# A change to a kernel

A Trainium2 kernel in Tile for eight cores. Each change is traced through the code before it is run; then its result is given, and at the end why.

## The inputs

From the reference program:

~~~python
kernel_name = 'mk_sandwich_d1_jaxref_r4_da796e'
~~~

The reference program's inputs, by name, type and shape, before any split over the cores:

~~~text
L0_attn_x: bfloat16 [8, 512, 512]
L0_attn_w_attn: bfloat16 [512, 1536]
L0_attn_b_attn: bfloat16 [1536]
L0_attn_w_proj: bfloat16 [512, 512]
L0_attn_b_proj: bfloat16 [512]
L0_ffn_w_fc: bfloat16 [2048, 512]
L0_ffn_w_proj: bfloat16 [512, 2048]
~~~

## The kernel

This version passes the check below.

~~~python
from contextlib import ExitStack
from concourse import mybir, bass
from concourse.libnrt import PhysicalAddress, get_dma_mask_from_physical, logical_to_physical_core_id
BF = mybir.dt.bfloat16
F32 = mybir.dt.float32
I32 = mybir.dt.int32
ACT = mybir.ActivationFunctionType
ALU = mybir.AluOpType
AX = mybir.AxisListType
ET = mybir.EngineType
T, E, H, HD, F = 512, 512, 16, 32, 2048
NT = T // 128
NE = E // 128
BUSY = (ET.PE, ET.Activation, ET.DVE, ET.Pool)
GROUPS = [list(range(8))]
ROOT_E = 22.625
V_SCALE = ROOT_E / E ** 0.5
def input_shard_spec():
    a = ("core_a", "core_b", "hbm")
    return {
        "L0_attn_x": (a, None, None),
        "L0_ffn_w_fc": (a, None),
        "L0_ffn_w_proj": (None, a),
    }
def kernel(tc, ins, outs):
    nc = tc.nc
    out = outs[0]
    V, S, G, PE = nc.vector, nc.scalar, nc.gpsimd, nc.tensor
    with ExitStack() as es:
        sb = es.enter_context(tc.sbuf_pool(name="sb", bufs=1))
        wk = es.enter_context(tc.sbuf_pool(name="wk", bufs=3))
        ps = es.enter_context(tc.psum_pool(name="ps", bufs=1))
        xin = ins["L0_attn_x"][0].rearrange("(i p) e -> p i e", p=128)
        wa = ins["L0_attn_w_attn"].rearrange("(c p) (w e) -> p c w e", p=128, w=3)
        x = [sb.tile([128, E], BF, name=f"x{i}") for i in range(NT)]
        wqk = [sb.tile([128, NE, 2, 256], BF, name=f"wqk{k}") for k in range(2)]
        wfc = sb.tile([128, 2, E], BF, name="wfc")
        wpj = sb.tile([128, NE, 256], BF, name="wpj")
        wv = sb.tile([128, NE, E], BF, name="wv")
        wo = sb.tile([128, NE, E], BF, name="wo")
        nc.sync.dma_start(out=x[0][:], in_=xin[:, 0, :])
        nc.scalar.dma_start(out=x[1][:], in_=xin[:, 1, :])
        nc.sync.dma_start(out=wqk[0][:, :, 0, :], in_=wa[:, :, 0, 0:256])
        nc.scalar.dma_start(out=wqk[0][:, :, 1, :], in_=wa[:, :, 1, 0:256])
        nc.sync.dma_start(out=wfc[:], in_=ins["L0_ffn_w_fc"].rearrange("(q p) d -> p q d", p=128))
        nc.sync.dma_start(out=wpj[:], in_=ins["L0_ffn_w_proj"].rearrange("(c p) h -> p c h", p=128))
        nc.sync.dma_start(out=wv[:], in_=wa[:, :, 2, :])
        nc.sync.dma_start(out=x[2][:], in_=xin[:, 2, :])
        nc.sync.dma_start(out=x[3][:], in_=xin[:, 3, :])
        nc.sync.dma_start(out=wqk[1][:, :, 0, :], in_=wa[:, :, 0, 256:512])
        nc.sync.dma_start(out=wqk[1][:, :, 1, :], in_=wa[:, :, 1, 256:512])
        nc.sync.dma_start(out=wo[:], in_=ins["L0_attn_w_proj"].rearrange("(c p) e -> p c e", p=128))
        ba = ins["L0_attn_b_attn"]
        bv = sb.tile([128, E], BF, name="bv")
        bqk_r = sb.tile([8, 128], BF, name="bqk_r")
        bo = sb.tile([1, E], BF, name="bo")
        es.enter_context(tc.manual_schedule(engines={ET.PE, ET.Activation, ET.DVE, ET.Pool}))
        wsrc = sb.tile([128, 512], BF, name="wsrc")
        V.memset(wsrc[:], 0.0)
        ident = sb.tile([128, 128], BF, name="ident")
        G.memset(ident[:], 0.0)
        G.affine_select(ident[:], ident[:], [[-1, 128]], ALU.not_equal, 1.0, base=0, channel_multiplier=1)
        nhalf = sb.tile([128, 8], F32, name="nhalf")
        G.memset(nhalf[:], -0.5)
        G.dma_start(out=bqk_r[:], in_=ba[0:1024].rearrange("(g p) -> g p", p=128))
        ones_f = sb.tile([128, 128], F32, name="ones_f")
        ones_b = sb.tile([128, 128], BF, name="ones_b")
        vaug = sb.tile([128, NT, H, HD + 1], BF, name="vaug")
        hT = [sb.tile([128, 16, 128], BF, name=f"hT{j}") for j in range(NT)]
        warm = ps.tile([128, 512], F32, name="warm", tag="mm", bufs=2)
        for _ in range(10):
            PE.matmul(warm[:], lhsT=wsrc[:, 0:128], rhs=wsrc[:], start=True, stop=True)
        def rsqrt(dst, src):
            G.tensor_tensor(dst, src, nhalf[:, 0:src.shape[-1]], ALU.pow)
        def transpose4(src4):
            t = ps.tile([128, 4, 128], BF, name="tp", tag="av", bufs=2)
            for c in range(4):
                PE.transpose(t[:, c, :], src4(c), ident[:])
            return t
        xnT = sb.tile([128, NE, T], BF, name="xnT")
        mv = sb.tile([128, NT, 2], F32, name="mv1")
        ve = sb.tile([128, NT], F32, name="ve1")
        r1 = [sb.tile([128, 1], F32, name=f"r1_{k}") for k in range(NT)]
        sums = sb.tile([128, 2], F32, name="sums")
        junk = sb.tile([128, 1024], BF, name="junk")
        xn = {}
        def ln_stats(i):
            st = wk.tile([128, 6], F32, name="st")
            V.bn_stats(st[:], x[i][:])
            V.bn_aggr(mv[:, i, :], st[:])
            V.tensor_scalar(ve[:, i:i + 1], mv[:, i, 1:2], 1e-5, None, ALU.add)
            rsqrt(r1[i][:], ve[:, i:i + 1])
        def ln_stats_act(i):
            S.activation(junk[:, 0:E], x[i][:], ACT.Copy, accum_out=sums[:, 0:1])
            S.activation(junk[:, 0:E], x[i][:], ACT.Square, accum_out=sums[:, 1:2])
        def ln_stats_act2(i):
            V.tensor_scalar(mv[:, i, 0:1], sums[:, 0:1], 1.0 / E, None, ALU.mult)
            m2 = wk.tile([128, 1], F32, name="m2")
            V.scalar_tensor_tensor(m2[:], mv[:, i, 0:1], 1.0, mv[:, i, 0:1], ALU.mult, ALU.mult)
            V.tensor_scalar(mv[:, i, 1:2], sums[:, 1:2], 1.0 / E, 1e-5, ALU.mult, ALU.add)
            V.tensor_tensor(ve[:, i:i + 1], mv[:, i, 1:2], m2[:], ALU.subtract)
            rsqrt(r1[i][:], ve[:, i:i + 1])
        def ln_apply(i):
            xn[i] = wk.tile([128, E], BF, name="xn", bufs=4)
            V.tensor_scalar(xn[i][:], x[i][:], mv[:, i, 0:1], r1[i][:], ALU.subtract, ALU.mult)
        def x_T(i, copy):
            t = transpose4(lambda c: xn[i][:, c * 128:(c + 1) * 128])
            copy(xnT[:, :, i * 128:(i + 1) * 128], t[:])
        def v_proj(i):
            p = ps.tile([128, E], F32, name="mm", tag="mm", bufs=2)
            for c in range(NE):
                PE.matmul(p[:], lhsT=xnT[:, c, i * 128:(i + 1) * 128], rhs=wv[:, c, :], start=c == 0, stop=c == NE - 1)
            V.scalar_tensor_tensor(vaug[:, i, :, 0:HD], p[:].rearrange("p (h d) -> p h d", d=HD), V_SCALE,
                                   bv[:].rearrange("p (h d) -> p h d", d=HD), ALU.mult, ALU.add)
        asum = sb.tile([128, 2], F32, name="asum")
        every_s = sb.tile([128, 8, 2], F32, name="every_s")
        bqk = sb.tile([128, 4, 2], F32, name="bqk")
        w1r = sb.tile([128, NE, 256], BF, name="w1r")
        w2r = sb.tile([128, 2, E], BF, name="w2r")
        ln_stats_act(1)
        ln_stats(0)
        ln_stats_act2(1)
        ln_apply(0)
        ln_apply(1)
        G.dma_start(out=bv[:], in_=ba[1024:1536].partition_broadcast(128))
        G.dma_start(out=bo[:], in_=ins["L0_attn_b_proj"][:].rearrange("(o e) -> o e", o=1))
        G.memset(vaug[:, :, :, HD:HD + 1], ROOT_E)
        G.memset(ones_f[:], 1.0)
        G.memset(ones_b[:], 1.0)
        x_T(0, S.copy)
        x_T(1, S.copy)
        tb = ps.tile([128, 8], BF, name="tb", tag="mm", bufs=2)
        PE.transpose(tb[:], bqk_r[:], ident[0:8, 0:8])
        V.tensor_copy(bqk[:], tb[:].rearrange("p (w g) -> p g w", w=2))
        S.activation(junk[:], wfc[:].rearrange("p c o -> p (c o)"), ACT.Abs, accum_out=asum[:, 0:1])
        S.activation(junk[:], wpj[:].rearrange("p c o -> p (c o)"), ACT.Abs, accum_out=asum[:, 1:2])
        with tc.collective(replica_groups=GROUPS, shared_outs=[every_s[:]], sems=1) as cc:
            cc.remote_dma_broadcast_einops(every_s[:], asum[:], remote_sem=cc.sems[0], repeat="R p f -> S p R f")
            cc.wait_inc(cc.sems[0], 16, acquire=[every_s[:]])
        qk = [sb.tile([128, 4, 2, 256], BF, name=f"qk{k}") for k in range(2)]
        O = [sb.tile([128, 2, E], BF, name=f"O{j}") for j in range(2)]
        ri_all = sb.tile([128, 16, 2, 2], F32, name="ri_all")
        def qk_proj(half, g):
            p = ps.tile([128, 2, 256], F32, name="mm", tag="mm", bufs=2)
            for which in range(2):
                w = wqk[g // 2][:, :, which, (g % 2) * 128:(g % 2 + 1) * 128]
                for c in range(NE):
                    PE.matmul(p[:, which, :], lhsT=w[:, c, :], rhs=xnT[:, c, half * 256:half * 256 + 256], start=c == 0, stop=c == NE - 1)
            V.tensor_tensor(qk[half][:, g], p[:], bqk[:, g, :].unsqueeze(2).to_broadcast([128, 2, 256]), ALU.add)
        class Unit:
            def __init__(self, g, pr, half):
                self.g, self.pr, self.half = g, pr, half
                self.q0 = half * 256
                tiles = [(i, max(self.q0, i * 128)) for i in range(2 * half + 2)]
                self.chunks = [tiles] if half == 0 else [tiles[0:2], tiles[2:4]]
                self.pt = {}
            def scores(self, n):
                g, pr, q0 = self.g, self.pr, self.q0
                ch = self.chunks[n]
                sc = ps.tile([128, 2, 512], F32, name="sc", tag="sc", bufs=2)
                p = wk.tile([128, 2, 512], BF, name="pt", bufs=6)
                off = 0
                for i, t0 in ch:
                    w = q0 + 256 - t0
                    for hh in range(2):
                        a = 32 * (2 * pr + hh)
                        PE.matmul(sc[:, hh, off:off + w], lhsT=qk[i // 2][a:a + 32, g, 1, (i % 2) * 128:(i % 2 + 1) * 128],
                                  rhs=qk[self.half][a:a + 32, g, 0, t0 - q0:256], start=True, stop=True, tile_position=(a, 0))
                    self.pt[i] = (p, off, t0)
                    off += w
                S.activation(p[:, :, 0:off], sc[:, :, 0:off], ACT.Exp)
                for i, t0 in ch:
                    if i * 128 >= q0:
                        o = self.pt[i][1]
                        G.affine_select(p[:, :, o:o + 128], p[:, :, o:o + 128], [[0, 2], [1, 128]], ALU.is_ge, 0.0, base=0, channel_multiplier=-1)
            def values(self):
                g, pr, half = self.g, self.pr, self.half
                bank = ps.tile([128, 512], F32, name="av", tag="av", bufs=2)
                av = bank[:, 0:4 * HD + 4].rearrange("p (j h d) -> p j h d", j=2, h=2)
                for _ in range(2):
                    PE.matmul(bank[:, 256:512], lhsT=wsrc[:, 0:128], rhs=wsrc[:, 0:256], start=True, stop=True)
                for jj in range(2):
                    j = 2 * half + jj
                    for hh in range(2):
                        for i in range(j + 1):
                            p, o, t0 = self.pt[i]
                            o += j * 128 - t0
                            PE.matmul(av[:, jj, hh, :], lhsT=p[:, hh, o:o + 128], rhs=vaug[:, i, 4 * g + 2 * pr + hh, :], start=i == 0, stop=i == j)
                ri = ri_all[:, half * 8 + 2 * g + pr]
                V.reciprocal(ri, av[:, :, :, HD])
                c0 = 128 * g + 64 * pr
                V.tensor_tensor(O[half][:, :, c0:c0 + 64].rearrange("p j (h d) -> p j h d", d=HD), av[:, :, :, 0:HD],
                                ri.unsqueeze(3).to_broadcast([128, 2, 2, HD]), ALU.mult)
        cnt = sb.tile([128, 1], F32, name="cnt")
        flag = sb.tile([1, 1], I32, name="flag")
        def count_safe():
            lo = wk.tile([128, 64], F32, name="lo", bufs=1)
            f = ri_all[:].rearrange("p u j h -> p (u j h)")
            V.tensor_scalar(lo[:], f, 2.0 ** -60, None, ALU.is_gt)
            V.scalar_tensor_tensor(lo[:], f, 2.0 ** 60, lo[:], ALU.is_lt, ALU.mult, accum_out=cnt[:])
        def set_flag():
            n = ps.tile([1, 1], F32, name="n", tag="av", bufs=2)
            PE.matmul(n[:], lhsT=cnt[:], rhs=ones_f[:, 0:1], start=True, stop=True)
            V.tensor_scalar(flag[:], n[:], 64.0 * 128 - 0.5, None, ALU.is_lt)
        def attention_true_max():
            for h in range(H):
                g, a = h // 4, 32 * (h % 4)
                for j in range(NT):
                    w = (j + 1) * 128
                    sc = ps.tile([128, 512], F32, name="sc1", tag="av", bufs=2)
                    for i in range(j + 1):
                        PE.matmul(sc[:, i * 128:(i + 1) * 128], lhsT=qk[j // 2][a:a + 32, g, 0, (j % 2) * 128:(j % 2 + 1) * 128],
                                  rhs=qk[i // 2][a:a + 32, g, 1, (i % 2) * 128:(i % 2 + 1) * 128], start=True, stop=True, tile_position=(a, 0))
                    s = wk.tile([128, E], F32, name="zz", bufs=2)
                    V.tensor_copy(s[:, 0:w], sc[:, 0:w])
                    G.affine_select(s[:, w - 128:w], s[:, w - 128:w], [[-1, 128]], ALU.is_ge, -3e38, base=0, channel_multiplier=1)
                    nm = wk.tile([128, 1], F32, name="nmu")
                    V.tensor_reduce(nm[:], s[:, 0:w], axis=AX.X, op=ALU.max)
                    V.tensor_scalar(nm[:], nm[:], -1.0, None, ALU.mult)
                    p = wk.tile([128, 2, 512], BF, name="pt", bufs=6)
                    S.activation(p[:, 0, 0:w], s[:, 0:w], ACT.Exp, bias=nm[:])
                    t = ps.tile([128, 4, 128], BF, name="tp", tag="av", bufs=2)
                    for i in range(j + 1):
                        PE.transpose(t[:, i, :], p[:, 0, i * 128:(i + 1) * 128], ident[:])
                    V.tensor_copy(p[:, 1, 0:w], t[:].rearrange("p i t -> p (i t)")[:, 0:w])
                    av = ps.tile([128, HD + 1], F32, name="av1", tag="av", bufs=2)
                    for i in range(j + 1):
                        PE.matmul(av[:], lhsT=p[:, 1, i * 128:(i + 1) * 128], rhs=vaug[:, i, h, :], start=i == 0, stop=i == j)
                    ri = wk.tile([128, 1], F32, name="mu2")
                    V.reciprocal(ri[:], av[:, HD:HD + 1])
                    V.tensor_scalar(O[j // 2][:, j % 2, h * HD:(h + 1) * HD], av[:, 0:HD], ri[:], None, ALU.mult)
        gam = sb.tile([128, 2], F32, name="gam")
        thr = sb.tile([128, 2], F32, name="thr")
        nthr = sb.tile([128, 2], F32, name="nthr")
        w1m = sb.tile([128, 1024], BF, name="w1m")
        w2m = sb.tile([128, 1024], BF, name="w2m")
        csm = sb.tile([128, 4], F32, name="csm")
        w1T = sb.tile([128, 8, 1024], BF, name="w1T")
        w2T = sb.tile([128, 8, 1024], BF, name="w2T")
        cs8 = sb.tile([128, 8, 4], F32, name="cs8")
        csb = sb.tile([128, E], F32, name="csb")
        def w_transposes(n):
            if n < 2:
                t = transpose4(lambda c: wfc[:, n, c * 128:(c + 1) * 128])
                V.tensor_copy(w1r[:, :, n * 128:(n + 1) * 128], t[:])
            else:
                q = n - 2
                t = transpose4(lambda c: wpj[:, c, q * 128:(q + 1) * 128])
                V.tensor_copy(w2r[:, q, :].rearrange("p (c o) -> p c o", o=128), t[:])
        tot = sb.tile([128, 2], F32, name="tot")
        def totals():
            V.tensor_reduce(tot[:], every_s[:].rearrange("p r f -> p f r"), axis=AX.X, op=ALU.add)
        def gammas():
            pg = ps.tile([128, 2], F32, name="pg", tag="av", bufs=2)
            PE.matmul(pg[:], lhsT=ones_f[:], rhs=tot[:], start=True, stop=True)
            V.tensor_scalar(gam[:], pg[:], 1.0 / (F * E), None, ALU.mult)
            V.tensor_scalar(thr[:], gam[:], 1e-6, 0.5, ALU.add, ALU.mult)
            V.tensor_scalar(nthr[:], thr[:], -1.0, None, ALU.mult)
        def ternary(k, src, dst):
            f = src[:].rearrange("p c o -> p (c o)")
            lt = wk.tile([128, 1024], BF, name="lt", bufs=1)
            V.tensor_scalar(lt[:], f, nthr[:, k:k + 1], None, ALU.is_lt)
            V.scalar_tensor_tensor(dst[:], f, thr[:, k:k + 1], lt[:], ALU.is_gt, ALU.subtract)
        def my_colsum():
            pc = ps.tile([128, 4], F32, name="pc", tag="av", bufs=2)
            for c in range(4):
                for q in range(2):
                    PE.matmul(pc[:, c:c + 1], lhsT=w2m[:, q * 512 + c * 128:q * 512 + c * 128 + 128], rhs=ones_b[:, 0:1], start=q == 0, stop=q == 1)
            V.tensor_copy(csm[:], pc[:])
        cs = sb.tile([128, 4], F32, name="cs")
        dg = sb.tile([128, 4, 128], F32, name="dg")
        def colsum_diag():
            V.tensor_reduce(cs[:], cs8[:].rearrange("p r c -> p c r"), axis=AX.X, op=ALU.add)
            for c in range(4):
                V.tensor_scalar(dg[:, c, :], ident[:], cs[:, c:c + 1], None, ALU.mult)
        def colsum():
            pcs = ps.tile([128, E], F32, name="pcs", tag="av", bufs=2)
            for c in range(4):
                PE.matmul(pcs[:, c * 128:(c + 1) * 128], lhsT=ones_f[:], rhs=dg[:, c, :], start=True, stop=True)
            V.tensor_copy(csb[:], pcs[:])
        x1 = [sb.tile([128, E], F32, name=f"x1_{j}") for j in range(NT)]
        mr = [sb.tile([128, 1], F32, name=f"mr{j}") for j in range(NT)]
        x2 = [sb.tile([128, E], BF, name=f"x2_{j}") for j in range(NT)]
        oT = [sb.tile([128, NE, 128], BF, name=f"oT{j}") for j in range(NT)]
        x2T = [sb.tile([128, NE, 128], BF, name=f"x2T{j}") for j in range(NT)]
        def stats(src):
            st = wk.tile([128, 6], F32, name="st")
            V.bn_stats(st[:], src)
            m = wk.tile([128, 2], F32, name="m")
            V.bn_aggr(m[:], st[:])
            return m
        pj = {}
        def bridge(j, tag="mm"):
            t = transpose4(lambda c: O[j // 2][:, j % 2, c * 128:(c + 1) * 128])
            V.tensor_copy(oT[j][:], t[:])
            yield
            if j not in pj:
                pj[j] = ps.tile([128, E], F32, name="mm", tag=tag, bufs=2)
            p = pj[j]
            for c in range(NE):
                PE.matmul(p[:], lhsT=oT[j][:, c, :], rhs=wo[:, c, :], start=c == 0, stop=False)
            PE.matmul(p[:], lhsT=ones_b[0:1, :], rhs=bo[:], start=False, stop=True)
            yield
            m = stats(p[:])
            v = wk.tile([128, 1], F32, name="v")
            V.tensor_scalar(v[:], m[:, 1:2], 1e-5, None, ALU.add)
            r = wk.tile([128, 1], F32, name="r")
            rsqrt(r[:], v[:])
            yield
            V.scalar_tensor_tensor(x1[j][:], p[:], r[:], x[j][:], ALU.mult, ALU.add)
            V.tensor_tensor(mr[j][:], m[:, 0:1], r[:], ALU.mult)
            m = stats(x1[j][:])
            v = wk.tile([128, 1], F32, name="v")
            V.tensor_scalar(v[:], m[:, 1:2], 1.0 + 1e-6, 1e-11, ALU.mult, ALU.add)
            r = wk.tile([128, 1], F32, name="r")
            rsqrt(r[:], v[:])
            yield
            V.tensor_scalar(x2[j][:], x1[j][:], m[:, 0:1], r[:], ALU.subtract, ALU.mult)
            yield
            t = transpose4(lambda c: x2[j][:, c * 128:(c + 1) * 128])
            V.tensor_copy(x2T[j][:], t[:])
            yield
        w1v = w1T[:].rearrange("p r (c q o) -> p r c q o", c=NE, q=2)
        w2v = w2T[:].rearrange("p r (q o) -> p r q o", q=2)
        res = [sb.tile([128, E], BF, name=f"res{j}") for j in range(NT)]
        h2 = {}
        def ffn1_up(j, k0, dst):
            for kk in range(4):
                k = k0 + kk
                for c in range(NE):
                    PE.matmul(dst[:, kk * 128:(kk + 1) * 128], lhsT=w1v[:, k // 2, c, k % 2, :], rhs=x2T[j][:, c, :], start=c == 0, stop=c == NE - 1)
        def gelu(j, k0, n, src):
            S.activation(hT[j][:, k0:k0 + n, :], src, ACT.Gelu, scale=gam[:, 0:1])
        def ffn1(j, half):
            sc = ps.tile([128, 2, 512], F32, name="sc", tag="sc", bufs=2)
            for q in range(2):
                ffn1_up(j, half * 8 + q * 4, sc[:, q, :])
            gelu(j, half * 8, 8, sc[:].rearrange("p b (k t) -> p (b k) t", t=128))
        def squares(j):
            if j not in h2:
                h2[j] = wk.tile([128, 16, 128], BF, name="h2", bufs=2)
            for half in range(2):
                h = hT[j][:, half * 8:half * 8 + 8, :]
                V.tensor_tensor(h2[j][:, half * 8:half * 8 + 8, :], h, h, ALU.mult)
        acc = {}
        def sums(j):
            gr = ps.tile([128, 2], F32, name="gr", tag="av", bufs=2)
            for n, src in ((0, hT[j]), (1, h2[j])):
                for k in range(16):
                    PE.matmul(gr[:, n:n + 1], lhsT=src[:, k, :], rhs=ones_b[:, 0:1], start=k == 0, stop=k == 15)
            acc[j, 0] = gr
        def product(j):
            if (j, 1) not in acc:
                acc[j, 1] = ps.tile([128, E], F32, name="mm", tag="mm", bufs=2)
            for k in range(16):
                PE.matmul(acc[j, 1][:], lhsT=hT[j][:, k, :], rhs=w2v[:, k // 2, k % 2, :], start=k == 0, stop=k == 15)
        def finish(j):
            gr, p = acc[j, 0], acc[j, 1]
            nmu = wk.tile([128, 1], F32, name="nmu")
            V.tensor_scalar(nmu[:], gr[:, 0:1], -1.0 / F, None, ALU.mult)
            mu2 = wk.tile([128, 1], F32, name="mu2")
            V.tensor_scalar(mu2[:], nmu[:], nmu[:], -1e-6, ALU.mult, ALU.add)
            v = wk.tile([128, 1], F32, name="v")
            V.scalar_tensor_tensor(v[:], gr[:, 1:2], 1.0 / F, mu2[:], ALU.mult, ALU.subtract)
            r = wk.tile([128, 1], F32, name="r")
            rsqrt(r[:], v[:])
            z = wk.tile([128, E], F32, name="z", bufs=2)
            V.scalar_tensor_tensor(z[:], csb[:], nmu[:], p[:], ALU.mult, ALU.add)
            m = stats(z[:])
            cj = wk.tile([128, 1], F32, name="cj")
            V.tensor_scalar(cj[:], r[:], gam[:, 1:2], None, ALU.mult)
            c2 = wk.tile([128, 1], F32, name="c2")
            V.tensor_tensor(c2[:], cj[:], cj[:], ALU.mult)
            v2 = wk.tile([128, 1], F32, name="v2")
            V.tensor_scalar(v2[:], m[:, 1:2], c2[:], 1e-5, ALU.mult, ALU.add)
            r2 = wk.tile([128, 1], F32, name="r2")
            rsqrt(r2[:], v2[:])
            g = wk.tile([128, 1], F32, name="g")
            V.tensor_tensor(g[:], r2[:], cj[:], ALU.mult)
            nk = wk.tile([128, 1], F32, name="nk")
            V.scalar_tensor_tensor(nk[:], m[:, 0:1], g[:], mr[j][:], ALU.mult, ALU.add)
            zz = wk.tile([128, E], F32, name="zz", bufs=2)
            V.tensor_scalar(zz[:], z[:], g[:], nk[:], ALU.mult, ALU.subtract)
            V.tensor_tensor(res[j][:], zz[:], x1[j][:], ALU.add)
        units = {(g, pr, h): Unit(g, pr, h) for g in range(4) for pr in range(2) for h in range(2)}
        A = lambda g, pr: units[g, pr, 0]
        B = lambda g, pr: units[g, pr, 1]
        br = [bridge(j) for j in range(NT)]
        step = lambda j: next(br[j])
        qk_proj(0, 0)
        qk_proj(0, 1)
        A(0, 0).scores(0)
        A(0, 1).scores(0)
        ln_stats(2)
        ln_stats(3)
        V.tensor_scalar(bv[:], bv[:], V_SCALE, None, ALU.mult)
        v_proj(0)
        A(1, 0).scores(0)
        v_proj(1)
        A(1, 1).scores(0)
        qk_proj(0, 2)
        A(0, 0).values()
        ln_apply(2)
        ln_apply(3)
        A(0, 1).values()
        A(2, 0).scores(0)
        qk_proj(0, 3)
        A(2, 1).scores(0)
        A(1, 0).values()
        w_transposes(0)
        w_transposes(1)
        totals()
        x_T(2, S.copy)
        x_T(3, S.copy)
        A(1, 1).values()
        A(3, 0).scores(0)
        gammas()
        w_transposes(2)
        w_transposes(3)
        A(3, 1).scores(0)
        qk_proj(1, 0)
        ternary(0, w1r, w1m)
        A(2, 0).values()
        v_proj(2)
        A(2, 1).values()
        B(0, 0).scores(0)
        A(3, 0).values()
        with tc.collective(replica_groups=GROUPS, shared_outs=[w1T[:], w2T[:], cs8[:]], sems=3) as cc:
            cc.remote_dma_broadcast_einops(w1T[:], w1m[:], remote_sem=cc.sems[0], repeat="R p f -> S p R f")
            ternary(1, w2r, w2m)
            B(0, 0).scores(1)
            A(3, 1).values()
            v_proj(3)
            B(0, 1).scores(0)
            step(0)
            qk_proj(1, 1)
            B(0, 1).scores(1)
            my_colsum()
            cc.remote_dma_broadcast_einops(w2T[:], w2m[:], remote_sem=cc.sems[1], repeat="R p f -> S p R f")
            cc.remote_dma_broadcast_einops(cs8[:], csm[:], remote_sem=cc.sems[2], repeat="R p f -> S p R f")
            cc.wait_inc(cc.sems[0], 16, acquire=[w1T[:]])
            cc.wait_inc(cc.sems[1], 16, acquire=[w2T[:]])
            cc.wait_inc(cc.sems[2], 16, acquire=[cs8[:]])
        B(0, 0).values()
        step(0)
        step(0)
        B(1, 0).scores(0)
        step(1)
        B(1, 0).scores(1)
        B(0, 1).values()
        qk_proj(1, 2)
        B(1, 1).scores(0)
        step(0)
        B(1, 1).scores(1)
        step(1)
        step(1)
        B(1, 0).values()
        step(0)
        B(2, 0).scores(0)
        qk_proj(1, 3)
        B(2, 0).scores(1)
        B(1, 1).values()
        step(1)
        B(2, 1).scores(0)
        step(0)
        B(2, 1).scores(1)
        B(2, 0).values()
        step(1)
        B(3, 0).scores(0)
        colsum_diag()
        B(3, 0).scores(1)
        B(2, 1).values()
        step(1)
        early = [ps.tile([128, 512], F32, name="mm", tag="mm", bufs=2) for _ in range(2)]
        ffn1_up(0, 0, early[0][:])
        B(3, 1).scores(0)
        B(3, 1).scores(1)
        B(3, 0).values()
        colsum()
        ffn1_up(0, 4, early[1][:])
        gelu(0, 0, 4, early[0][:].rearrange("p (k t) -> p k t", t=128))
        gelu(0, 4, 4, early[1][:].rearrange("p (k t) -> p k t", t=128))
        B(3, 1).values()
        count_safe()
        step(2)
        step(3)
        ffn1(0, 1)
        step(2)
        step(3)
        set_flag()
        step(2)
        step(3)
        ffn1(1, 0)
        step(2)
        step(3)
        unsafe = nc.values_load(flag[0:1, 0:1], min_val=0, max_val=1, engines=BUSY)
        ffn1(1, 1)
        step(2)
        step(3)
        product(0)
        with tc.If(unsafe != 0, preferred_fallthrough_block=True):
            attention_true_max()
            pj.clear()
            for j in range(NT):
                for _ in bridge(j, "av"):
                    pass
            for j in range(2):
                ffn1(j, 0)
                ffn1(j, 1)
            product(0)
        product(1)
        squares(0)
        step(2)
        step(3)
        sums(0)
        squares(1)
        every = [sb.tile([128, 8, E], BF, name=f"every{j}") for j in range(NT)]
        ov = out.rearrange("b (j p) e -> p b j e", p=128)
        with tc.collective(replica_groups=GROUPS, shared_outs=[e[:] for e in every], sems=NT) as cc:
            def send(j):
                for arm in tc.SwitchCoreId([ET.Pool, ET.SP]):
                    rank = arm.logical % 8
                    chip = arm.logical - rank
                    phys = [logical_to_physical_core_id(chip + k, arm.node_id_4, trn_type="TRN2") for k in range(8)]
                    masks = [get_dma_mask_from_physical(phys[k], phys[0]) for k in range(8)]
                    if rank:
                        pa = PhysicalAddress.from_phys(phys[0], node_id=arm.node_id_4)
                        cc.remote_dma(every[j][:, rank, :], res[j][:], remote_sem=cc.sems[j], pid=pa.pnc, routing_id=pa.rid, dma_engine_mask=masks[rank])
                    else:
                        if j == 0:
                            cc.wait_entry_barrier(synchronizes=[every[k][:] for k in range(NT)])
                        nc.sync.dma_start(out=ov[:, 0, j, :], in_=res[j][:])
                        cc.wait_inc(cc.sems[j], sum(bin(m).count("1") for m in masks[1:]), acquire=[every[j][:]])
                        nc.sync.dma_start(out=ov[:, 1:8, j, :], in_=every[j][:, 1:8, :])
            finish(0)
            send(0)
            ffn1(2, 0)
            ffn1(2, 1)
            sums(1)
            finish(1)
            send(1)
            ffn1(3, 0)
            ffn1(3, 1)
            squares(2)
            product(2)
            sums(2)
            squares(3)
            finish(2)
            send(2)
            sums(3)
            product(3)
            finish(3)
            send(3)
~~~

## The check

Each version is built for the chip and then run in the instruction-level simulator with its race detector on. The run must end, and the outputs must be finite and agree with the reference within bounds. A version can fail by a data race, a semaphore race, a deadlock, NaN or inf, wrong values, a read of memory that it has not written, or a refusal by the build. The simulator fills memory that was never written with NaN and refuses most reads of bytes that still belong to an earlier tile. Tile gives a tile its slot at its first write; tiles of one tag take their slots in the order in which the code first writes them, while other ready work may be reordered; a deadlock over slots is found when the kernel is built. The race detector takes semaphore waits and drains, with what follows from them, as order. Queue order serves between TensorE's matmuls and transposes, except in the row-tile case below; on another engine it does not order a compute instruction's write after an earlier compute instruction's read, whatever the distance. It also counts as data races, when nothing orders them, two engines on one PSUM bank and 32-partition quadrant, reads included; two matmuls from different row tiles of one tiling mode into one bank and quadrant; and two Pool instructions in which different Q7 cores both read or both write the same 16 partitions, the cores being counted from each operand's start partition. A wait on an engine's compute instruction covers its earlier compute instructions. Most reads of SBUF or PSUM bytes last written under another tensor's name are refused, padding included.

## Change 1, to the kernel above

~~~diff
--- before.py
+++ after.py
@@ -14,6 +14,7 @@
 BUSY = (ET.PE, ET.Activation, ET.DVE, ET.Pool)
 GROUPS = [list(range(8))]
 ROOT_E = 22.625
+WARM = 2
 V_SCALE = ROOT_E / E ** 0.5
 def input_shard_spec():
     a = ("core_a", "core_b", "hbm")
@@ -39,9 +40,9 @@
         wv = sb.tile([128, NE, E], BF, name="wv")
         wo = sb.tile([128, NE, E], BF, name="wo")
         nc.sync.dma_start(out=x[0][:], in_=xin[:, 0, :])
-        nc.scalar.dma_start(out=x[1][:], in_=xin[:, 1, :])
+        nc.sync.dma_start(out=x[1][:], in_=xin[:, 1, :])
         nc.sync.dma_start(out=wqk[0][:, :, 0, :], in_=wa[:, :, 0, 0:256])
-        nc.scalar.dma_start(out=wqk[0][:, :, 1, :], in_=wa[:, :, 1, 0:256])
+        nc.sync.dma_start(out=wqk[0][:, :, 1, :], in_=wa[:, :, 1, 0:256])
         nc.sync.dma_start(out=wfc[:], in_=ins["L0_ffn_w_fc"].rearrange("(q p) d -> p q d", p=128))
         nc.sync.dma_start(out=wpj[:], in_=ins["L0_ffn_w_proj"].rearrange("(c p) h -> p c h", p=128))
         nc.sync.dma_start(out=wv[:], in_=wa[:, :, 2, :])
@@ -62,11 +63,13 @@
         G.affine_select(ident[:], ident[:], [[-1, 128]], ALU.not_equal, 1.0, base=0, channel_multiplier=1)
         nhalf = sb.tile([128, 8], F32, name="nhalf")
         G.memset(nhalf[:], -0.5)
+        G.dma_start(out=bv[:], in_=ba[1024:1536].partition_broadcast(128))
         G.dma_start(out=bqk_r[:], in_=ba[0:1024].rearrange("(g p) -> g p", p=128))
         ones_f = sb.tile([128, 128], F32, name="ones_f")
         ones_b = sb.tile([128, 128], BF, name="ones_b")
         vaug = sb.tile([128, NT, H, HD + 1], BF, name="vaug")
         hT = [sb.tile([128, 16, 128], BF, name=f"hT{j}") for j in range(NT)]
+        S.activation(nhalf[:, 4:8], nhalf[:, 0:4], ACT.Exp)
         warm = ps.tile([128, 512], F32, name="warm", tag="mm", bufs=2)
         for _ in range(10):
             PE.matmul(warm[:], lhsT=wsrc[:, 0:128], rhs=wsrc[:], start=True, stop=True)
@@ -122,13 +125,12 @@
         ln_stats_act2(1)
         ln_apply(0)
         ln_apply(1)
-        G.dma_start(out=bv[:], in_=ba[1024:1536].partition_broadcast(128))
         G.dma_start(out=bo[:], in_=ins["L0_attn_b_proj"][:].rearrange("(o e) -> o e", o=1))
         G.memset(vaug[:, :, :, HD:HD + 1], ROOT_E)
         G.memset(ones_f[:], 1.0)
         G.memset(ones_b[:], 1.0)
         x_T(0, S.copy)
-        x_T(1, S.copy)
+        x_T(1, V.tensor_copy)
         tb = ps.tile([128, 8], BF, name="tb", tag="mm", bufs=2)
         PE.transpose(tb[:], bqk_r[:], ident[0:8, 0:8])
         V.tensor_copy(bqk[:], tb[:].rearrange("p (w g) -> p g w", w=2))
@@ -139,7 +141,7 @@
             cc.wait_inc(cc.sems[0], 16, acquire=[every_s[:]])
         qk = [sb.tile([128, 4, 2, 256], BF, name=f"qk{k}") for k in range(2)]
         O = [sb.tile([128, 2, E], BF, name=f"O{j}") for j in range(2)]
-        ri_all = sb.tile([128, 16, 2, 2], F32, name="ri_all")
+        ri_all = sb.tile([128, 8, 2, 4], F32, name="ri_all")
         def qk_proj(half, g):
             p = ps.tile([128, 2, 256], F32, name="mm", tag="mm", bufs=2)
             for which in range(2):
@@ -147,50 +149,51 @@
                 for c in range(NE):
                     PE.matmul(p[:, which, :], lhsT=w[:, c, :], rhs=xnT[:, c, half * 256:half * 256 + 256], start=c == 0, stop=c == NE - 1)
             V.tensor_tensor(qk[half][:, g], p[:], bqk[:, g, :].unsqueeze(2).to_broadcast([128, 2, 256]), ALU.add)
-        class Unit:
-            def __init__(self, g, pr, half):
-                self.g, self.pr, self.half = g, pr, half
+        class Quad:
+            def __init__(self, g, half):
+                self.g, self.half = g, half
                 self.q0 = half * 256
                 tiles = [(i, max(self.q0, i * 128)) for i in range(2 * half + 2)]
                 self.chunks = [tiles] if half == 0 else [tiles[0:2], tiles[2:4]]
                 self.pt = {}
             def scores(self, n):
-                g, pr, q0 = self.g, self.pr, self.q0
-                ch = self.chunks[n]
-                sc = ps.tile([128, 2, 512], F32, name="sc", tag="sc", bufs=2)
-                p = wk.tile([128, 2, 512], BF, name="pt", bufs=6)
+                g, q0 = self.g, self.q0
+                sc = [ps.tile([128, 2, 512], F32, name="sc", tag="sc", bufs=2) for _ in range(2)]
                 off = 0
-                for i, t0 in ch:
+                for i, t0 in self.chunks[n]:
                     w = q0 + 256 - t0
-                    for hh in range(2):
-                        a = 32 * (2 * pr + hh)
-                        PE.matmul(sc[:, hh, off:off + w], lhsT=qk[i // 2][a:a + 32, g, 1, (i % 2) * 128:(i % 2 + 1) * 128],
+                    for h in range(4):
+                        a = 32 * h
+                        PE.matmul(sc[h // 2][:, h % 2, off:off + w], lhsT=qk[i // 2][a:a + 32, g, 1, (i % 2) * 128:(i % 2 + 1) * 128],
                                   rhs=qk[self.half][a:a + 32, g, 0, t0 - q0:256], start=True, stop=True, tile_position=(a, 0))
-                    self.pt[i] = (p, off, t0)
                     off += w
-                S.activation(p[:, :, 0:off], sc[:, :, 0:off], ACT.Exp)
-                for i, t0 in ch:
-                    if i * 128 >= q0:
-                        o = self.pt[i][1]
-                        G.affine_select(p[:, :, o:o + 128], p[:, :, o:o + 128], [[0, 2], [1, 128]], ALU.is_ge, 0.0, base=0, channel_multiplier=-1)
+                for pr in range(2):
+                    p = wk.tile([128, 2, 512], BF, name="pt", bufs=6)
+                    S.activation(p[:, :, 0:off], sc[pr][:, :, 0:off], ACT.Exp)
+                    o = 0
+                    for i, t0 in self.chunks[n]:
+                        self.pt[pr, i] = (p, o, t0)
+                        o += q0 + 256 - t0
+                    if off < 512:
+                        m = p[:].rearrange("p h (c b t) -> p h c b t", c=2, b=2)[:, :, :, 0, :]
+                        G.affine_select(m, m, [[0, 2], [0, 2], [1, 128]], ALU.is_ge, 0.0, base=0, channel_multiplier=-1)
             def values(self):
-                g, pr, half = self.g, self.pr, self.half
+                g, half = self.g, self.half
                 bank = ps.tile([128, 512], F32, name="av", tag="av", bufs=2)
-                av = bank[:, 0:4 * HD + 4].rearrange("p (j h d) -> p j h d", j=2, h=2)
-                for _ in range(2):
-                    PE.matmul(bank[:, 256:512], lhsT=wsrc[:, 0:128], rhs=wsrc[:, 0:256], start=True, stop=True)
-                for jj in range(2):
-                    j = 2 * half + jj
-                    for hh in range(2):
+                av = bank[:, 0:8 * HD + 8].rearrange("p (j h d) -> p j h d", j=2, h=4)
+                for _ in range(WARM):
+                    PE.matmul(bank[:, 8 * HD + 8:512], lhsT=wsrc[:, 0:128], rhs=wsrc[:, 0:504 - 8 * HD], start=True, stop=True)
+                for h in range(4):
+                    for jj in range(2):
+                        j = 2 * half + jj
                         for i in range(j + 1):
-                            p, o, t0 = self.pt[i]
+                            p, o, t0 = self.pt[h // 2, i]
                             o += j * 128 - t0
-                            PE.matmul(av[:, jj, hh, :], lhsT=p[:, hh, o:o + 128], rhs=vaug[:, i, 4 * g + 2 * pr + hh, :], start=i == 0, stop=i == j)
-                ri = ri_all[:, half * 8 + 2 * g + pr]
+                            PE.matmul(av[:, jj, h, :], lhsT=p[:, h % 2, o:o + 128], rhs=vaug[:, i, 4 * g + h, :], start=i == 0, stop=i == j)
+                ri = ri_all[:, half * 4 + g]
                 V.reciprocal(ri, av[:, :, :, HD])
-                c0 = 128 * g + 64 * pr
-                V.tensor_tensor(O[half][:, :, c0:c0 + 64].rearrange("p j (h d) -> p j h d", d=HD), av[:, :, :, 0:HD],
-                                ri.unsqueeze(3).to_broadcast([128, 2, 2, HD]), ALU.mult)
+                V.tensor_tensor(O[half][:, :, 128 * g:128 * g + 128].rearrange("p j (h d) -> p j h d", d=HD), av[:, :, :, 0:HD],
+                                ri.unsqueeze(3).to_broadcast([128, 2, 4, HD]), ALU.mult)
         cnt = sb.tile([128, 1], F32, name="cnt")
         flag = sb.tile([1, 1], I32, name="flag")
         def count_safe():
@@ -279,7 +282,7 @@
                 PE.matmul(pcs[:, c * 128:(c + 1) * 128], lhsT=ones_f[:], rhs=dg[:, c, :], start=True, stop=True)
             V.tensor_copy(csb[:], pcs[:])
         x1 = [sb.tile([128, E], F32, name=f"x1_{j}") for j in range(NT)]
-        mr = [sb.tile([128, 1], F32, name=f"mr{j}") for j in range(NT)]
+        nmr = [sb.tile([128, 1], F32, name=f"nmr{j}") for j in range(NT)]
         x2 = [sb.tile([128, E], BF, name=f"x2_{j}") for j in range(NT)]
         oT = [sb.tile([128, NE, 128], BF, name=f"oT{j}") for j in range(NT)]
         x2T = [sb.tile([128, NE, 128], BF, name=f"x2T{j}") for j in range(NT)]
@@ -308,7 +311,7 @@
             rsqrt(r[:], v[:])
             yield
             V.scalar_tensor_tensor(x1[j][:], p[:], r[:], x[j][:], ALU.mult, ALU.add)
-            V.tensor_tensor(mr[j][:], m[:, 0:1], r[:], ALU.mult)
+            V.scalar_tensor_tensor(nmr[j][:], m[:, 0:1], -1.0, r[:], ALU.mult, ALU.mult)
             m = stats(x1[j][:])
             v = wk.tile([128, 1], F32, name="v")
             V.tensor_scalar(v[:], m[:, 1:2], 1.0 + 1e-6, 1e-11, ALU.mult, ALU.add)
@@ -350,12 +353,17 @@
                     PE.matmul(gr[:, n:n + 1], lhsT=src[:, k, :], rhs=ones_b[:, 0:1], start=k == 0, stop=k == 15)
             acc[j, 0] = gr
         def product(j):
+            n = 2 if j == NT - 1 else 1
             if (j, 1) not in acc:
-                acc[j, 1] = ps.tile([128, E], F32, name="mm", tag="mm", bufs=2)
-            for k in range(16):
-                PE.matmul(acc[j, 1][:], lhsT=hT[j][:, k, :], rhs=w2v[:, k // 2, k % 2, :], start=k == 0, stop=k == 15)
+                acc[j, 1] = [ps.tile([128, E], F32, name="mm", tag="mm", bufs=2) for _ in range(n)]
+            w = E // n
+            for i, p in enumerate(acc[j, 1]):
+                for k in range(16):
+                    PE.matmul(p[:, 0:w], lhsT=hT[j][:, k, :], rhs=w2v[:, k // 2, k % 2, i * w:i * w + w], start=k == 0, stop=k == 15)
+        def exact(j):
+            S.activation(x1[j][:], x1[j][:], ACT.Identity, bias=nmr[j][:])
         def finish(j):
-            gr, p = acc[j, 0], acc[j, 1]
+            gr, ps_ = acc[j, 0], acc[j, 1]
             nmu = wk.tile([128, 1], F32, name="nmu")
             V.tensor_scalar(nmu[:], gr[:, 0:1], -1.0 / F, None, ALU.mult)
             mu2 = wk.tile([128, 1], F32, name="mu2")
@@ -365,122 +373,105 @@
             r = wk.tile([128, 1], F32, name="r")
             rsqrt(r[:], v[:])
             z = wk.tile([128, E], F32, name="z", bufs=2)
-            V.scalar_tensor_tensor(z[:], csb[:], nmu[:], p[:], ALU.mult, ALU.add)
-            m = stats(z[:])
+            st = wk.tile([128, len(ps_), 6], F32, name=f"st{len(ps_)}", bufs=2)
+            w = E // len(ps_)
             cj = wk.tile([128, 1], F32, name="cj")
-            V.tensor_scalar(cj[:], r[:], gam[:, 1:2], None, ALU.mult)
             c2 = wk.tile([128, 1], F32, name="c2")
-            V.tensor_tensor(c2[:], cj[:], cj[:], ALU.mult)
+            for i, p in enumerate(ps_):
+                V.scalar_tensor_tensor(z[:, i * w:i * w + w], csb[:, i * w:i * w + w], nmu[:], p[:, 0:w], ALU.mult, ALU.add)
+                V.bn_stats(st[:, i, :], z[:, i * w:i * w + w])
+                if i == 0:
+                    V.tensor_scalar(cj[:], r[:], gam[:, 1:2], None, ALU.mult)
+                    V.tensor_tensor(c2[:], cj[:], cj[:], ALU.mult)
+            m = wk.tile([128, 2], F32, name="m")
+            V.bn_aggr(m[:], st[:])
             v2 = wk.tile([128, 1], F32, name="v2")
             V.tensor_scalar(v2[:], m[:, 1:2], c2[:], 1e-5, ALU.mult, ALU.add)
             r2 = wk.tile([128, 1], F32, name="r2")
             rsqrt(r2[:], v2[:])
+            V.tensor_scalar(z[:], z[:], m[:, 0:1], None, ALU.subtract)
             g = wk.tile([128, 1], F32, name="g")
             V.tensor_tensor(g[:], r2[:], cj[:], ALU.mult)
-            nk = wk.tile([128, 1], F32, name="nk")
-            V.scalar_tensor_tensor(nk[:], m[:, 0:1], g[:], mr[j][:], ALU.mult, ALU.add)
-            zz = wk.tile([128, E], F32, name="zz", bufs=2)
-            V.tensor_scalar(zz[:], z[:], g[:], nk[:], ALU.mult, ALU.subtract)
-            V.tensor_tensor(res[j][:], zz[:], x1[j][:], ALU.add)
-        units = {(g, pr, h): Unit(g, pr, h) for g in range(4) for pr in range(2) for h in range(2)}
-        A = lambda g, pr: units[g, pr, 0]
-        B = lambda g, pr: units[g, pr, 1]
+            for i in range(len(ps_)):
+                V.scalar_tensor_tensor(res[j][:, i * w:i * w + w], z[:, i * w:i * w + w], g[:], x1[j][:, i * w:i * w + w], ALU.mult, ALU.add)
+        A = [Quad(g, 0) for g in range(4)]
+        B = [Quad(g, 1) for g in range(4)]
         br = [bridge(j) for j in range(NT)]
         step = lambda j: next(br[j])
         qk_proj(0, 0)
         qk_proj(0, 1)
-        A(0, 0).scores(0)
-        A(0, 1).scores(0)
+        A[0].scores(0)
+        v_proj(0)
         ln_stats(2)
         ln_stats(3)
         V.tensor_scalar(bv[:], bv[:], V_SCALE, None, ALU.mult)
-        v_proj(0)
-        A(1, 0).scores(0)
+        qk_proj(0, 2)
+        A[1].scores(0)
         v_proj(1)
-        A(1, 1).scores(0)
-        qk_proj(0, 2)
-        A(0, 0).values()
         ln_apply(2)
         ln_apply(3)
-        A(0, 1).values()
-        A(2, 0).scores(0)
+        A[0].values()
         qk_proj(0, 3)
-        A(2, 1).scores(0)
-        A(1, 0).values()
+        A[2].scores(0)
+        x_T(2, S.copy)
         w_transposes(0)
         w_transposes(1)
+        A[1].values()
+        x_T(3, S.copy)
         totals()
-        x_T(2, S.copy)
-        x_T(3, S.copy)
-        A(1, 1).values()
-        A(3, 0).scores(0)
-        gammas()
+        A[3].scores(0)
         w_transposes(2)
         w_transposes(3)
-        A(3, 1).scores(0)
+        gammas()
         qk_proj(1, 0)
+        A[2].values()
         ternary(0, w1r, w1m)
-        A(2, 0).values()
         v_proj(2)
-        A(2, 1).values()
-        B(0, 0).scores(0)
-        A(3, 0).values()
+        B[0].scores(0)
+        A[3].values()
+        v_proj(3)
         with tc.collective(replica_groups=GROUPS, shared_outs=[w1T[:], w2T[:], cs8[:]], sems=3) as cc:
             cc.remote_dma_broadcast_einops(w1T[:], w1m[:], remote_sem=cc.sems[0], repeat="R p f -> S p R f")
+            step(0)
             ternary(1, w2r, w2m)
-            B(0, 0).scores(1)
-            A(3, 1).values()
-            v_proj(3)
-            B(0, 1).scores(0)
+            B[0].scores(1)
+            qk_proj(1, 1)
+            step(1)
             step(0)
-            qk_proj(1, 1)
-            B(0, 1).scores(1)
+            B[0].values()
+            B[1].scores(0)
             my_colsum()
             cc.remote_dma_broadcast_einops(w2T[:], w2m[:], remote_sem=cc.sems[1], repeat="R p f -> S p R f")
             cc.remote_dma_broadcast_einops(cs8[:], csm[:], remote_sem=cc.sems[2], repeat="R p f -> S p R f")
             cc.wait_inc(cc.sems[0], 16, acquire=[w1T[:]])
             cc.wait_inc(cc.sems[1], 16, acquire=[w2T[:]])
             cc.wait_inc(cc.sems[2], 16, acquire=[cs8[:]])
-        B(0, 0).values()
         step(0)
-        step(0)
-        B(1, 0).scores(0)
-        step(1)
-        B(1, 0).scores(1)
-        B(0, 1).values()
-        qk_proj(1, 2)
-        B(1, 1).scores(0)
-        step(0)
-        B(1, 1).scores(1)
         step(1)
         step(1)
-        B(1, 0).values()
+        B[1].scores(1)
+        qk_proj(1, 2)
         step(0)
-        B(2, 0).scores(0)
+        B[1].values()
+        B[2].scores(0)
+        step(1)
         qk_proj(1, 3)
-        B(2, 0).scores(1)
-        B(1, 1).values()
+        step(0)
+        B[2].scores(1)
         step(1)
-        B(2, 1).scores(0)
         step(0)
-        B(2, 1).scores(1)
-        B(2, 0).values()
+        B[2].values()
+        B[3].scores(0)
         step(1)
-        B(3, 0).scores(0)
         colsum_diag()
-        B(3, 0).scores(1)
-        B(2, 1).values()
-        step(1)
         early = [ps.tile([128, 512], F32, name="mm", tag="mm", bufs=2) for _ in range(2)]
         ffn1_up(0, 0, early[0][:])
-        B(3, 1).scores(0)
-        B(3, 1).scores(1)
-        B(3, 0).values()
+        B[3].scores(1)
         colsum()
         ffn1_up(0, 4, early[1][:])
         gelu(0, 0, 4, early[0][:].rearrange("p (k t) -> p k t", t=128))
         gelu(0, 4, 4, early[1][:].rearrange("p (k t) -> p k t", t=128))
-        B(3, 1).values()
+        B[3].values()
         count_safe()
         step(2)
         step(3)
@@ -508,6 +499,8 @@
                 ffn1(j, 0)
                 ffn1(j, 1)
             product(0)
+        for j in range(NT):
+            exact(j)
         product(1)
         squares(0)
         step(2)
@@ -516,8 +509,10 @@
         squares(1)
         every = [sb.tile([128, 8, E], BF, name=f"every{j}") for j in range(NT)]
         ov = out.rearrange("b (j p) e -> p b j e", p=128)
-        with tc.collective(replica_groups=GROUPS, shared_outs=[e[:] for e in every], sems=NT) as cc:
-            def send(j):
+        pieces = [(j, 0, E) for j in range(NT - 1)] + [(NT - 1, 0, E // 2), (NT - 1, E // 2, E)]
+        with tc.collective(replica_groups=GROUPS, shared_outs=[e[:] for e in every], sems=len(pieces)) as cc:
+            def send(n):
+                todo = pieces[n:] if n == NT - 1 else pieces[n:n + 1]
                 for arm in tc.SwitchCoreId([ET.Pool, ET.SP]):
                     rank = arm.logical % 8
                     chip = arm.logical - rank
@@ -525,13 +520,17 @@
                     masks = [get_dma_mask_from_physical(phys[k], phys[0]) for k in range(8)]
                     if rank:
                         pa = PhysicalAddress.from_phys(phys[0], node_id=arm.node_id_4)
-                        cc.remote_dma(every[j][:, rank, :], res[j][:], remote_sem=cc.sems[j], pid=pa.pnc, routing_id=pa.rid, dma_engine_mask=masks[rank])
+                        for k, (j, c0, c1) in enumerate(todo, n):
+                            cc.remote_dma(every[j][:, rank, c0:c1], res[j][:, c0:c1], remote_sem=cc.sems[k], pid=pa.pnc, routing_id=pa.rid,
+                                          dma_engine_mask=masks[rank])
                     else:
-                        if j == 0:
-                            cc.wait_entry_barrier(synchronizes=[every[k][:] for k in range(NT)])
+                        if n == 0:
+                            cc.wait_entry_barrier(synchronizes=[every[j][:] for j in range(NT)])
+                        j = todo[0][0]
                         nc.sync.dma_start(out=ov[:, 0, j, :], in_=res[j][:])
-                        cc.wait_inc(cc.sems[j], sum(bin(m).count("1") for m in masks[1:]), acquire=[every[j][:]])
-                        nc.sync.dma_start(out=ov[:, 1:8, j, :], in_=every[j][:, 1:8, :])
+                        for k, (j, c0, c1) in enumerate(todo, n):
+                            cc.wait_inc(cc.sems[k], sum(bin(m).count("1") for m in masks[1:]), acquire=[every[j][:, :, c0:c1]])
+                            nc.sync.dma_start(out=ov[:, 1:8, j, c0:c1], in_=every[j][:, 1:8, c0:c1])
             finish(0)
             send(0)
             ffn1(2, 0)
~~~

### Trace

1. The hunks in order.
 - `WARM = 2`, a Python constant.
 - x[1] and half of wqk[0] load from `nc.sync`; the bv load moves up; an ACT Exp writes `nhalf[:, 4:8]`; `x_T(1)` evacuates on VectorE.
 - `ri_all` becomes [128, 8, 2, 4]. `Unit` becomes `Quad`: tags "sc", "pt" and "av", four heads at a time.
 - `mr` becomes `nmr`, negated; `exact` adds it to x1 in place on ACT.
 - `product` gives a list of "mm" tiles, two for j = 3; `finish` works per tile and has new tags st1 and st2.
 - The main sequence is reordered: v_proj, steps and qk_proj, on tags "mm" and "av".
 - `send` uses five pieces and five semaphores.

2. Does the new Exp spoil `rsqrt`? `G.memset(nhalf[:], -0.5)` writes all eight columns first. `rsqrt` reads `nhalf[:, 0:src.shape[-1]]`, and every src is one column wide, so it reads column 0. The Exp writes columns 4 to 7. Closed by disjoint columns. The moved loads keep their destinations, and bv still has its own writer before `v_proj(0)`.

3. Do four row tiles meet in one bank? A "sc" tile is 2 × 512 fp32, two banks. Head 0 writes `sc[0][:, 0]`, head 1 `sc[0][:, 1]`, head 2 `sc[1][:, 0]` and head 3 `sc[1][:, 1]`: four banks, one row tile each. The second key tile returns each head to its own bank. The Trainium skill's PSUM page names the collision for different row tiles in one bank and quadrant, and none arises here. Banks in all: sc 4 + mm 2 + av 2 = 8.

4. Is the mask right? Half 0 has tiles (0, 0) and (1, 128), widths 256 and 128, so off = 384. Diagonal blocks start at 0 and 256. `"p h (c b t) -> p h c b t"` with b = 0 takes columns 0–127 and 256–383, all written by Exp. Half 1, chunk 0: 256 + 256 = 512, no mask, and keys 0 and 1 need none. Chunk 1: (2, 256) and (3, 384), again 384. Closed.

5. `values`: 2·4·33 = 264 columns; the warm matmul writes columns 264–511 (248) with rhs width 504 − 256 = 248. Each of the eight groups runs from start to stop before the next, so clearing the bank's bits breaks no open group. ri is [128, 2, 4] and O takes columns 128g + 32h, the head order that `vaug` index 4g + h uses. `count_safe` flattens 8·2·4 = 64 values. Tag "pt" has six slots: B[0] holds four, and B[1].scores(0) comes after B[0].values. Closed.

6. `v_proj(0)` now reads bv before `V.tensor_scalar(bv[:], bv[:], V_SCALE, ...)`. V_SCALE = 22.625/22.627 ≈ 0.9999; a relative change of 1e-4 lies below half a bf16 step. The values do not suffer.

7. `exact` after the If: do x1[2] and x1[3] exist? Five step(2)/step(3) pairs come before it; the fourth writes x1 and nmr, the fifth reads x1 into x2. The sixth touches only x2. `finish` gives (z − m)·g + x1 − mean·r, equal to the old formula. Sound.

8. `send(3)` enumerates k = 3 and 4 over pieces (3, 0, 256) and (3, 256, 512); the semaphores number five, and both sides use the same k. `product(3)` first writes two "mm" tiles after finish(2) has read its tile. Closed.

9. Now the "mm" tag, bufs=2, in the reordered middle. A bridge's second step first writes `pj[j]`; the fourth step's `V.scalar_tensor_tensor(x1[j][:], p[:], r[:], x[j][:], ...)` is its last read. Counting steps:
 - step(0) #1, qk_proj(1, 1) (short-lived), step(1) #1;
 - step(0) #2: pj[0] takes one mm slot;
 - B[0].values, B[1].scores(0), my_colsum: tags av and sc only;
 - step(0) #3: reads pj[0] for statistics;
 - step(1) #2: pj[1] takes the other slot;
 - step(1) #3;
 - B[1].scores(1);
 - `qk_proj(1, 2)`: a new mm tile;
 - step(0) #4: last read of pj[0].

10. Can qk_proj(1, 2) get a slot? pj[0] waits for step(0) #4 and pj[1] for a later step(1) #4; both come later in the code. The old sequence put step(0) #4 before step(1) #2, so at its qk_proj(1, 2) only pj[0] was live; at its qk_proj(1, 3) only pj[1].

11. Could the last read of pj[0] run early? It is a VectorE instruction, and its data are ready after step(0) #3. But `tc.manual_schedule(engines={ET.PE, ET.Activation, ET.DVE, ET.Pool})` names DVE, which by its name holds that engine to the written order. Ahead of the read on DVE stands `V.tensor_tensor(qk[half][:, g], p[:], ...)` of qk_proj(1, 2), which waits for the matmuls, which wait for the slot, which waits for the read. The cycle closes: PE matmul → release of pj[0] → DVE step(0) #4 → DVE qk add → PE matmul. Only a scheduler free to hoist the DVE read would escape.

12. The other pairs: pj[2] and pj[3] live together, but between them only sc and av tiles are first written until `product(0)`, after their fourth steps. `early` is drained by the two gelus first. qk_proj(1, 3) follows both fourth steps. Only qk_proj(1, 2) is exposed.

13. Weighing: the masks, banks, the `exact` order and the pieces hold by the lines quoted. The slot cycle depends on no data, and is met while the schedule is built. Doubt remains only over how strictly the manual schedule fixes DVE's order. The forecast is a deadlock over the "mm" slots at `qk_proj(1, 2)`.

Verdict before the run: it deadlocks (chance of passing: 13 in 100).

### Result

The version deadlocked.

~~~text
concourse.bass_interp.DeadlockException: Deadlock detected!
Tile mm_691 (needed by I-692, InstMatmult from kernel.py::150) is waiting for a slot of tag 'mm' (without tag= or offset=, a tile's tag is its name) of pool 'ps' (bufs=2); all of that tag's slots are held by mm_585, mm_661.
If the tiles on a line above must be live at the same time, raise bufs= for their tag or give some of them another tag.
Core 0, ins I-693, InstMatmult from kernel.py::150 deadlocked waiting for instruction I-692, InstMatmult from kernel.py::150 to start in instruction I-693
Core 0, ins I-694, InstMatmult from kernel.py::150 deadlocked waiting for instruction I-693, InstMatmult from kernel.py::150 to start in instruction I-694
Core 0, ins I-699, InstMatmult from kernel.py::150 deadlocked waiting for instruction I-698, InstMatmult from kernels/tile_own_1
~~~

## Trying a fix

Steps 9 to 11 found it: `mm_691`, needed by I-692 at line 150, is likely the tile of `qk_proj(1, 2)`; the holders `mm_585` and `mm_661` are likely `pj[0]` and `pj[1]`. The repair issues the fourth `step(0)` before that projection.

~~~diff
--- before.py
+++ after.py
@@ -451,6 +451,6 @@
         step(1)
         B[1].scores(1)
+        step(0)
         qk_proj(1, 2)
-        step(0)
         B[1].values()
         B[2].scores(0)
~~~

The last read of `pj[0]` now precedes the new "mm" tile on VectorE, and it depends on nothing that `qk_proj(1, 2)` produces. One slot is free while `pj[1]` holds the other. `B[2].scores(0)` still follows the projection, and tags "m" and "r" fit their three slots. A later fault may have been hidden, in the three-dimensional `bn_aggr` input or the split sends, but the printed counts and slices show none. Chance of passing: 87 in 100.

The patched version passed the check.

The run confirms that issuing the fourth `step(0)` before `qk_proj(1, 2)` removes the deadlock; the patched version was not run on a chip. The patch cures the fault. It gives up only the wish to have that projection ahead of the bridge step. It was not the only possible repair: by the printed order, writing the second and third `step(1)` after `qk_proj(1, 2)` and the fourth `step(0)` would also leave one slot free there. The three-dimensional `bn_aggr` input and the split sends passed with the rest, though no run tested those hunks alone. The printed order shows no other place to mend.

## Why change 1 failed

A new tile can be first written only when fewer than `bufs` tiles of its tag still await their last use. Where an engine keeps the written order and no other slot of the tag can come free, a last read that stands behind work needing the new tile never frees its slot. The rule comes from the slot limit and `tc.manual_schedule`. Before the change, the fourth `step(0)` preceded the second `step(1)`, so in the written order `pj[0]` had its last read before `pj[1]` was first written.

On a chip. The build stops while the instructions are being ordered, so no program exists and nothing reaches a chip.

The trace in hindsight. The forecast of a deadlock was right, and steps 9 to 11 decided it. Step 11 rested on a reading of the name `tc.manual_schedule`, that VectorE keeps the written order; the doubt that step 13 left over this is settled by the build, which found no way to free a slot. Step 12 holds as well: only `qk_proj(1, 2)` was exposed, and the patched version, which moves one call there, passed. The counts of 264 and 248 columns, 384 score columns, 64 values and five semaphores also hold.

To carry over. When calls are reordered under a manual schedule, list at each new first write of a tag the tiles whose last use stands later in the code, and compare their number with `bufs`. If it is smaller, a slot can come free. If it is not, at least one of those last uses must be able to run without the new tile: neither it nor anything ahead of it on its engine may wait for work that needs that tile. Generators stepped piecemeal, such as `bridge`, need their steps counted one by one.
